# A change to a kernel

A Trainium2 kernel in raw Bass for eight cores. Each change is traced through the code before it is run; then its result is given, and at the end why.

## The inputs

From the reference program:

~~~python
kernel_name = 'mk_seq_preln_d1_jaxref_1024_4bc10d'
def setup_inputs(seed: int = 0):
    np.random.seed(seed)
    _w = jnp.asarray
    def _L0_attn_setup():
        import jax, jax.numpy as jnp
        import numpy as np
        B, T, C = (2, 2048, 1024)
        H, HS = (16, 64)
        key = jax.random.key(seed)
        k1, k2, k3, k4 = jax.random.split(key, 4)
        x = jax.random.normal(k1, (B, T, C), dtype=jnp.float32)
        w_qkv = jax.random.normal(k2, (H, 3 * HS, C), dtype=jnp.float32) * C ** (-0.5)
        w_proj = jax.random.normal(k3, (C, C), dtype=jnp.float32) * C ** (-0.5)
        b_proj = jax.random.normal(k4, (C,), dtype=jnp.float32) * 0.01
        return {'x': x, 'w_qkv': w_qkv, 'w_proj': w_proj, 'b_proj': b_proj}
    _L0_attn_in = _L0_attn_setup()
    def _L0_ffn_setup():
        import jax, jax.numpy as jnp
        import numpy as np
        D_IN, D_HID = (1024, 4096)
        def _ternary(key, shape):
            return jax.random.randint(key, shape, -1, 2).astype(jnp.float32)
        def _tlin(x, w, s):
            return jnp.einsum('bsi,oi->bso', x, w) * s
        key = jax.random.key(seed)
        ks = jax.random.split(key, 12)
        inv = lambda fan: 1.0 / np.sqrt(fan).astype(np.float32)
        return {'x': jax.random.normal(ks[0], (4, 2048, D_IN), dtype=jnp.float32), 'w1_w': _ternary(ks[1], (D_HID, D_IN)), 'w1_s': jax.random.uniform(ks[2], (D_HID,), dtype=jnp.float32) * inv(D_IN), 'w2_w': _ternary(ks[3], (D_HID, D_IN)), 'w2_s': jax.random.uniform(ks[4], (D_HID,), dtype=jnp.float32) * inv(D_IN), 'h1_w': _ternary(ks[5], (D_HID, D_HID)), 'h1_s': jax.random.uniform(ks[6], (D_HID,), dtype=jnp.float32) * inv(D_HID), 'h2_w': _ternary(ks[7], (D_HID, D_HID)), 'h2_s': jax.random.uniform(ks[8], (D_HID,), dtype=jnp.float32) * inv(D_HID), 'w3_w': _ternary(ks[9], (D_IN, D_HID)), 'w3_s': jax.random.uniform(ks[10], (D_IN,), dtype=jnp.float32) * inv(D_HID)}
    _L0_ffn_in = _L0_ffn_setup()
    _d = {
        "L0_attn_x": _L0_attn_in["x"],
        "L0_attn_w_qkv": _L0_attn_in["w_qkv"],
        "L0_attn_w_proj": _L0_attn_in["w_proj"],
        "L0_attn_b_proj": _L0_attn_in["b_proj"],
        "L0_ffn_w1_w": _L0_ffn_in["w1_w"],
        "L0_ffn_w1_s": _L0_ffn_in["w1_s"],
        "L0_ffn_w2_w": _L0_ffn_in["w2_w"],
        "L0_ffn_w2_s": _L0_ffn_in["w2_s"],
        "L0_ffn_h1_w": _L0_ffn_in["h1_w"],
        "L0_ffn_h1_s": _L0_ffn_in["h1_s"],
        "L0_ffn_h2_w": _L0_ffn_in["h2_w"],
        "L0_ffn_h2_s": _L0_ffn_in["h2_s"],
        "L0_ffn_w3_w": _L0_ffn_in["w3_w"],
        "L0_ffn_w3_s": _L0_ffn_in["w3_s"],
    }
    _x0 = _d["L0_attn_x"]
    _d["L0_attn_x"] = jax.random.normal(jax.random.fold_in(jax.random.key(seed), 1), (16, 2048, 1024), dtype=_x0.dtype)
    del _x0
    return _d
~~~

## The kernel

This version passes the check below. Parts that the changes do not touch are left out, as marked.

~~~python
from contextlib import ExitStack
import numpy as np
import concourse.bass as bass
import concourse.mybir as mybir
from concourse.bass_utils import run_bass_kernel_spmd
F32 = mybir.dt.float32
BF16 = mybir.dt.bfloat16
AF = mybir.ActivationFunctionType
ALU = mybir.AluOpType
AX = mybir.AxisListType
def real_cfg():
    return dict(B=2, T=2048, C=1024, H=16, DH=4096, SW=1024)
class Plan:
    def __init__(self, B, T, NHP, NTC, dist):
        NQT, self.NQC = T // 128, T // 512
# ... lines 16 to 46 stand in the diff
                for tt in range(NQC):
                    self.fill += [("q", g + 2, tt), ("k", g + 2, tt)]
            if g // 2 + 1 < G // 2:
# ... lines 50 to 56 stand in the diff
                for i in tiles:
                    lns += [("ln", 1, i), ("la", 1, i)]
            late = []
            tiles = dist(g)
            if tiles:
                late = [("pl", i) for i in tiles[:2]] + [None] * (20 if len(tiles) == 1 else 4)
                for i in tiles:
                    late += [("pb", i)] + [("pj", i, c) for c in range(4)]
                    if i + 2 in tiles:
                        late.append(("pl", i + 2))
                    late += [("pa", i)]
            items = [x for qc in range(NQC) for x in self.main(qc)]
            self.weave(g, items, [side, lns, late])
        while self.late:
            self.value(self.late.pop(0))
        for item in self.norms:
# ... lines 73 to 79 stand in the diff
            self.number[e] = n
            if kind in ("s1", "nt", "tr") or (kind == "pj" and e[2] == 0):
                k = 0 if ended[0] <= ended[1] else 1
                self.slot[e], self.before[e] = k, holder[k]
                holder[k] = e
                ended[k] = len(self.events) if kind == "pj" else at
# ... lines 86 to 93 stand in the diff
        self.events.append(event)
        if kind in ("q", "k", "v") and event[3] == 1:
            self.events.append((kind + "e",) + event[1:3])
        if kind == "nt":
            self.events.append(("nr",) + event[1:])
        if kind == "tr":
            self.events.append(("te", event[1]))
        if kind == "pj" and event[2] == 3:
            self.events.append(("res", event[1]))
    def main(self, qc):
        return [(qc, h, kt) for h in range(2) for kt in range(4 * qc + 4)]
    def qk(self, g, tt):
        return [(kind, g, tt, c) for kind in ("q", "k") for c in range(2)]
    def v(self, vg, tp):
        return [("v", vg, tp, c) for c in range(2)]
    def first_pass(self, g, qc):
        out = [("s1", g, qt, kc) for qt in range(4 * qc, 4 * qc + 4) for kc in range(qc + 1)]
        return out + [("nm", g, qc)]
    def pass_of(self, g):
        parts = [self.first_pass(g, qc) for qc in range(self.NQC)]
# ... lines 114 to 120 stand in the diff
                out.append(("ld", 0, i + 4))
# ... lines 122 to 132 stand in the diff
        pieces = []
        given = 0
        for n, (qc, h, kt) in enumerate(items):
            self.add("s2", g, qc, h, kt)
            self.late.append((g, qc, h, kt))
            for k, stream in enumerate(streams):
                upto = (n + 1) * len(stream) // len(items)
                for item in stream[done[k]:upto]:
                    if item:
                        self.add(*item)
                    if self.norms:
                        self.add(*self.norms.pop(0))
                done[k] = upto
            if pieces:
                self.add(*pieces.pop(0))
            elif given < (n + 1) * spare // len(items) and self.fill:
                unit = self.fill.pop(0)
                given += 1
                self.add(*unit, 0)
                pieces.append(unit + (1,))
            if len(self.late) > 3:
                last = self.value(self.late.pop(0))
                if last:
                    while pieces:
                        self.add(*pieces.pop(0))
                    if self.fill:
                        unit = self.fill.pop(0)
                        self.add(*unit, 0)
                        self.add(*unit, 1)
        while pieces:
            self.add(*pieces.pop(0))
        while self.fill:
            unit = self.fill.pop(0)
            self.add(*unit, 0)
            self.add(*unit, 1)
    def value(self, item):
        g, qc, h, kt = item
        self.add("av", g, qc, h, kt)
        if kt < 4 * qc + 3:
            return False
        while self.norms:
            self.add(*self.norms.pop(0))
        self.add("n0", g, qc, h)
        self.norms += [("n2", g, qc, h)] + [("n3", g, qc)] * h
        return True
def build(cfg):
    B, T, C, H, DH, SW = (cfg[k] for k in ("B", "T", "C", "H", "DH", "SW"))
    NCC, NQT, NQC, NHP, TOK, ND = C // 128, T // 128, T // 512, H // 2, B * T, DH // 128
    G, NSW = B * NHP, TOK // SW
    NTC, TH = SW // 128, SW // 512
# ... lines 183 to 192 left out
    plan = Plan(B, T, NHP, NTC, dist)
    num = plan.number
# ... lines 195 to 197 left out
        return dt(name, shape, F32, kind="ExternalInput").ap()
    x_in = inp("x", [TOK, C])
    wqk_in = inp("wqkT", [NHP, 128, NCC * 256])
    wv_in = inp("wvT", [NHP // 2, 128, NCC * 256])
# ... lines 202 to 209 left out
    ident_in = inp("ident", [128, 128])
    mask_in = inp("mask", [128, 128])
# ... lines 212 to 223 left out
    at = [(base + 31) // 32 * 32]
    def sb(name, n, dtype=BF16):
        a = nc.alloc_sbuf_tensor_at(name, [128, n], dtype, offset=at[0]).ap()
        at[0] = (at[0] + n * (2 if dtype == BF16 else 4) + 31) // 32 * 32
        return a
    ident, mask = sb("ident_s", 128), sb("mask_s", 128)
# ... lines 230 to 244 left out
    QA = [sb(f"QA{k}", T) for k in range(3)]
    QB = [sb("QB0", T)]
    wqk = [sb(f"wqk{k}", NCC * 256) for k in range(2)]
    wv = [sb(f"wv{k}", NCC * 256) for k in range(2)]
    QB += [sb(f"QB{k}", T) for k in range(1, 3)]
    KA, KB = ([sb(f"{n}{k}", T) for k in range(3)] for n in ("KA", "KB"))
    Vb = [sb(f"V{k}", NQT * 2 * 192) for k in range(2)]
    Pt = [sb(f"Pt{k}", 512) for k in range(8)]
    nmz = [sb(f"nmz{k}", 512) for k in range(2)]
# ... lines 254 to 261 left out
    at[0] = phase0
# ... lines 263 to 272 left out
    at[0] = t0
    low = sb("sums_low", (2 * NH - EL) * 512)
    sums.append(sb("sums2", 512, F32))
    assert at[0] <= g0
    at[0] = g0
# ... lines 278 to 281 left out
    at[0] = g0
# ... lines 283 to 296 left out
    ring = [st.enter_context(nc.psum_tensor(f"ring{k}", [128, 1024], F32)).ap() for k in range(2)]
    spair = st.enter_context(nc.psum_tensor("spair", [128, 1024], F32)).ap()
    opair = st.enter_context(nc.psum_tensor("opair", [128, 1024], F32)).ap()
    sps = [spair[:, :512], spair[:, 512:]]
# ... lines 301 to 308 stand in the diff
    s_xa = [sem(f"xa_loaded{k}") for k in range(4)]
    s_st, s_mv = sem("ln_stats"), sem("ln_mean_var")
    s_ve, s_rs, s_ap = sem("ln_var_eps"), sem("ln_rstd"), sem("ln_applied")
    s_xt = [sem(f"xnT_written{k}") for k in range(2)]
    s_tr, s_te = sem("xn_transposed"), sem("xnT_copied")
    s_q, s_k, s_v = sem("q_chunk"), sem("k_chunk"), sem("v_pair")
    s_qe, s_ke, s_ve2 = sem("q_copied"), sem("k_copied"), sem("v_copied")
    s_s1, s_mx, s_nm = sem("scores1"), sem("part_max"), sem("row_max")
    s_nt, s_nr = sem("max_rows"), sem("max_rows_copied")
    s_s2, s_ex, s_av, s_o = sem("scores2"), sem("exp_done"), sem("value_step"), sem("value_done")
    s_n0 = sem("o_copied")
    s_n1, s_rc, s_n2, s_n3 = sem("l_transposed"), sem("l_recip"), sem("r_transposed"), sem("o_normalised")
    s_ot = [sem(f"oT_stored{k}") for k in range(4)]
    s_xb, s_bb = [sem(f"xb_loaded{k}") for k in range(2)], sem("xb_biased")
    s_ol, s_wp = [sem(f"oT_loaded{k}") for k in range(3)], sem("wproj_cast")
    s_xb2 = [sem(f"xb_late_loaded{k}") for k in range(3)]
    s_pj, s_x1 = sem("proj_tile"), sem("x1_ready")
    s_x1s = [sem(f"x1_stored{k}") for k in range(2)]
    s_xs = [sem(f"xn2_stored{k}") for k in range(2)]
    s_x1p = [sem(f"x1_late_stored{k}") for k in range(2)]
    s_xsp = [sem(f"xn2_late_stored{k}") for k in range(2)]
    s_xt2 = [sem(f"xln2_written{k}") for k in range(2)]
    s_wf = [sem(f"wf_loaded{k}") for k in range(3)]
    s_ga, s_gb, s_si, s_hm = sem("w1_group"), sem("w2_group"), sem("silu_done"), sem("h_done")
    s_g, s_ge = sem("h12_group"), sem("h12_gelu")
    s_y, s_ye, s_yt = sem("w3_group"), sem("y_done"), sem("y_transposed")
    s_x2l = [sem(f"x2_loaded{k}") for k in range(2)]
    s_x2, s_out = sem("x2_ready"), sem("out_stored")
    s_ws, s_wss = sem("weight_sums"), sem("weight_sums_stored")
    s_wh = [[sem(f"wf_half_loaded{k}{j}") for j in range(2)] for k in range(3)]
    s_sa, s_sb, s_sc = sem("sum_b11_b22"), sem("sum_b11_b12"), sem("diff_b12_b22")
    s_sd, s_se = sem("diff_b21_b11"), sem("sum_b21_b22")
    s_m, s_pc, s_pa = sem("product"), sem("product_copied"), sem("product_added")
    def psum_free(t, event):
        before = plan.before[event]
        if before is None:
            return
        kind = before[0]
        if kind == "s1":
            t.wait_ge(s_mx, num[before])
        elif kind == "nt":
            t.wait_ge(s_nr, 2 * num["nr", before[1], before[2]])
        elif kind == "tr":
            t.wait_ge(s_te, before[1] + 1)
        elif kind == "pj":
            t.wait_ge(s_x1, before[1] + 1)
        elif kind == "q":
            t.wait_ge(s_qe, 2 * num["qe", before[1], before[2]])
        elif kind == "k":
# ... lines 358 to 363 stand in the diff
        if b == 0:
            t.wait_ge(s_te, last + 1)
            return
        n = (b - 1) * NQT + last + 1
# ... lines 368 to 379 stand in the diff
        for n in range(0, ND, 4):
            casts.append(("w12", w12B[n:n + 4].rearrange("a p n -> (a p) n"),
                          w12_in[n:n + 4].rearrange("a p n -> (a p) n")))
        for name, to, of, count in (("h1", h1B, h1_in, ND), ("h2", h2B, h2_in, ND), ("w3", w3B, w3_in, NCC)):
            for n in range(0, count, 2):
                casts.append((name, to[n:n + 2].rearrange("a p n -> (a p) n"),
                              of[n:n + 2].rearrange("a p n -> (a p) n")))
        early = len(casts)
        started = -1
        given = 0
# ... lines 390 to 400 stand in the diff
            elif e[0] == "ve" and e[2] == 0 and 1 <= e[1] < G // 2 - 1:
                to = e[1] + 1
                p.wait_ge(s_v, num["ve", to - 2, NQT // 2 - 1])
                p.dma_start(out=wv[to % 2], in_=wv_in[to % (NHP // 2)]).then_inc(s_wv[to % 2], 16)
            elif e[0] == "zero":
                set_zero(p, e[1])
            if e[0] == "s2" and e[1] > 0 and e[3:] in ((0, 0), (1, 0)) and e[2] >= NQC - 2:
                part = 2 * (e[2] - NQC + 2) + e[3] + 1
                upto = (4 * (e[1] - 1) + part) * early // (4 * (G - 1))
                if upto > given:
                    p.wait_ge(s_ex, num[e] - 4)
                for name, to, of in casts[given:upto]:
                    p.dma_start(out=to, in_=of, max_dma_last_dim=8192).then_inc(s_cw[name], 16)
# ... lines 414 to 419 stand in the diff
                if n < NQT + 2:
                    p.wait_ge(s_tr, NQT)
                else:
                    p.wait_ge(s_xt[n % 2], 16 * ((n - NQT) // 2))
# ... lines 424 to 430 left out
        for oc in range(ND):
            for q in tiles_after(oc):
# ... lines 433 to 436 left out
                p.wait_ge(s_ap, B * NQT + q + 1)
# ... lines 438 to 444 left out
    def sum_e(p, s, layer, c):
        src = hT if layer == 0 else gT
# ... lines 447 to 451 left out
        else:
            p.wait_ge(s_m, 7 * NH * n - 1)
            p.wait_ge(s_ge, (s * 2 * ND) * TH + 4 * (4 * c + 4))
# ... lines 455 to 467 stand in the diff
            p.wait_ge(s_xb[q % 2], 16 * (q // 2 + 1))
        else:
            p.wait_ge(s_xb2[(q - NA) % 3], 16 * ((q - NA) // 3 + 1))
        p.tensor_tensor(out=xb(q), in0=xb(q), in1=bbc, op=ALU.add).then_inc(s_bb, 1)
    def normalise_row(p, q):
        n = B * NQT + q
        ln_scale(p, n)
        p.wait_ge(s_rs, n + 1)
        if q < 2:
            p.wait_ge(s_xt[q % 2], 16 * ((B - 1) * NQT // 2))
# ... lines 478 to 484 left out
    def ln_scale(p, n):
        p.wait_ge(s_mv, n + 1)
        p.tensor_scalar(out=vare[n % 2], in0=mv[n % 4][:, 1:2], scalar1=1e-5, scalar2=None,
                        op0=ALU.add).then_inc(s_ve, 1)
# ... lines 489 to 492 left out
    def ln_apply(eng, n, src, dst):
        eng.tensor_scalar(out=dst, in0=src, scalar1=mv[n % 4][:, 0:1], scalar2=rstd[n % 2],
                          op0=ALU.subtract, op1=ALU.mult).then_inc(s_ap, 1)
    def scale_out(p, event):
        g, qc = event[1:]
        u = g * NQC + qc
        p.wait_ge(s_n2, num["n2", g, qc, 1])
        p.wait_ge(s_n0, num["n0", g, qc, 1])
# ... lines 501 to 503 left out
    def sync_program(e):
        started = False
        for ev in plan.events:
            if ev[0] == "ld":
                n = ev[1] * NQT + ev[2]
# ... lines 509 to 511 left out
            elif ev[0] == "ln" and not started:
                started = True
                for dst, src in ((identf, ident_in), (w1sv, w1s), (w2sv, w2s), (h1sv, h1s), (h2sv, h2s),
                                 (w3sv, w3s), (bbc, bproj_bc)):
                    e.dma_start(out=dst, in_=src).then_inc(s_constf, 16)
# ... lines 517 to 522 left out
            elif ev[0] == "n3":
                g, qc = ev[1:3]
                u = g * NQC + qc
                e.wait_ge(s_n3, num[ev])
                e.dma_start(out=oT_hbm[g % NHP][:, g // NHP * T + qc * 512: g // NHP * T + qc * 512 + 512],
                            in_=oT[u % 4]).then_inc(s_ot[u % 4], 16)
            elif ev[0] == "pl":
                q = ev[1]
                if q == 0:
                    e.wait_ge(s_ap, B * NQT)
                    for k in range(4):
                        e.wait_ge(s_ot[k], 16 * ((G - NHP) * NQC // 4))
                load_tile(e, q)
            elif ev[0] == "pa":
                q = ev[1]
                store_x1(e, q)
                e.wait_ge(s_ap, B * NQT + q + 1)
                if q == 0:
                    e.wait_ge(s_v, num["ve", (G - NHP) // 2 - 1, NQT // 2 - 1])
                    e.wait_ge(s_k, num["ke", G - NHP - 1, NQC - 1])
# ... lines 543 to 548 left out
        e.wait_ge(s_k, plan.total["ke"])
        e.wait_ge(s_v, plan.total["ve"])
        for s in range(NSW):
            for n in range(W12N):
                if s == 0 and n == 0:
                    e.wait_ge(s_cw["w12"], 16 * (ND // 4))
                if s == 0 and n == 2:
                    e.wait_ge(s_av, plan.total["av"])
# ... lines 557 to 566 left out
                if s == 0 and n == 2:
                    for k in range(4):
                        e.wait_ge(s_ot[k], 16 * (G * NQC // 4))
# ... lines 570 to 577 left out
            for layer, (name, src) in enumerate((("h1", h1B), ("h2", h2B))):
                if s == 0:
                    e.wait_ge(s_cw[name], 16 * (ND // 2))
                for oc in range(ND):
# ... lines 582 to 589 left out
                    e.dma_start(out=wf[nw % 3][:, :ND * 128], in_=src[order(oc)]).then_inc(s_wf[nw % 3], 16)
# ... lines 591 to 647 left out
    def load_xln2(e, s):
# ... lines 649 to 657 left out
        for i in range(NTC):
            q = s * NTC + i
            e.dma_start(out=xln2.rearrange("p (cc x) -> p cc x", x=SW)[:, :, i * 128:(i + 1) * 128],
# ... lines 661 to 683 left out
    def proj_qk(t, kind, g, tt, c):
        b = g // NHP
        if c == 0:
            t.wait_ge(s_wqk[g % 2], 16 * (g // 2 + 1))
            ln_ready(t, b, 4 * tt + 3)
# ... lines 689 to 695 stand in the diff
            m.then_inc(s_q if kind == "q" else s_k, 1)
    def proj_v(t, vg, tp, c):
        b = vg * 2 // NHP
        tok = 2 * tp + c
        if c == 0:
            t.wait_ge(s_wv[vg % 2], 16 * (vg // 2 + 1))
# ... lines 702 to 708 stand in the diff
            m.then_inc(s_v, 1)
    def turn_rows(t, event):
        i = event[1]
        t.wait_ge(s_ap, i + 1)
        psum_free(t, event)
        to = slot(event).bitcast(BF16)
        for cc in range(NCC):
            m = t.transpose(to[:, cc * 128:(cc + 1) * 128], xn[i % 2][:, cc * 128:(cc + 1) * 128], ident)
        m.then_inc(s_tr, 1)
    def scores1(t, event):
        g, qt, kc = event[1:]
        k3 = g % 3
        diag = kc == qt // 4
        w = (qt % 4 + 1) * 128 if diag else 512
        t.wait_ge(s_qe, 2 * num["qe", g, qt // 4])
        t.wait_ge(s_ke, 2 * num["ke", g, qt // 4])
        psum_free(t, event)
        pair = ((QB[k3][64:128], KB[k3][64:128]), (QA[k3][0:64], KA[k3][0:64]))
        for i, (q, k) in enumerate(pair):
# ... lines 728 to 733 stand in the diff
        m.then_inc(s_s1, 1)
    def max_rows(t, event):
        g, qc = event[1:]
        t.wait_ge(s_nm, num["nm", g, qc])
        psum_free(t, event)
        z = nmz[num[event] % 2]
        for j in range(4):
            m = t.matmul(slot(event)[:, j * 128:(j + 1) * 128], z[:, j * 128:(j + 1) * 128], ident,
                         start=True, stop=True)
        m.then_inc(s_nt, 1)
    def scores2(t, event):
        g, qc, h, kt = event[1:]
        n = num[event]
        if kt == 0 and h == 0:
# ... lines 748 to 753 stand in the diff
        m = t.matmul(sps[n % 2][:, :512 - off], k[g % 3][:, kt * 128:(kt + 1) * 128],
                     q[g % 3][:, qc * 512 + off: qc * 512 + 512], start=True, stop=not diag)
        if diag:
            m = t.matmul(sps[n % 2][:, :128], mask, ident, start=False, stop=True)
        m.then_inc(s_s2, 1)
    def values(t, event):
        g, qc, h, kt = event[1:]
        n = num["s2", g, qc, h, kt]
        last = kt == 4 * qc + 3
        off = max(0, kt - 4 * qc) * 128
        if kt == 0:
            if g * NQC + qc > 0:
                before = (g, qc - 1) if qc > 0 else (g - 1, NQC - 1)
                emptied = num["n0", g, qc, 0] if h == 1 else num[("n0",) + before + (1,)]
                t.wait_ge(s_n0, emptied)
                t.wait_ge(s_n1, emptied)
            elif h == 1:
# ... lines 771 to 777 stand in the diff
        m = t.matmul(ops[:, off:512], v, Pt[n % 8][:, :512 - off], start=(kt == 0), stop=last)
        m.then_inc(s_av, 1)
    def proj_piece(t, to, q, c):
        oh, half = c // 2, c % 2
        for cc in range(half * (NCC // 2), (half + 1) * (NCC // 2)):
            m = t.matmul(to[:, oh * 512:(oh + 1) * 512], oTl[q % 3][:, cc * 128:(cc + 1) * 128],
                         wprojS[:, cc * C + oh * 512: cc * C + oh * 512 + 512],
                         start=(cc == 0), stop=(cc == NCC - 1))
# ... lines 786 to 801 left out
    def order(i):
        return i // 2 + i % 2 * NH
    def part_of(src, k, n, d, count=1):
        return src.rearrange("p (d x) -> p d x", x=SW)[:, k * NH + d: k * NH + d + count, n * 512:(n + 1) * 512]
    def sum_of(kind, d, count=1):
        if kind == "a":
            where, d = high, d
        elif kind == "b":
# ... lines 810 to 815 left out
    def strassen_product(t, s, layer, pair, k, w):
        i = PRODUCTS[k]
        src = hT if layer == 0 else gT
# ... lines 819 to 828 left out
        for d in range(NH):
# ... lines 830 to 839 left out
            x = (part_of(src, 1, 1, d) if i == 5 else part_of(src, 0, 0, d) if i == 2 else
                 part_of(src, 0, 1, d) if i == 3 else part_of(src, 1, 0, d) if i == 4 else
                 sum_of({1: "a", 6: "b", 7: "e"}[i], d))
            m = t.matmul(bank(i), w[:, d * 128:(d + 1) * 128], x[:, 0],
                         start=(d == 0), stop=(d == NH - 1))
        m.then_inc(s_m, 1)
# ... lines 846 to 852 stand in the diff
            elif e[0] == "v":
                proj_v(t, *e[1:])
            elif e[0] == "tr":
# ... lines 856 to 858 left out
            elif e[0] == "nt":
                max_rows(t, e)
            elif e[0] == "s2":
# ... lines 862 to 864 left out
            elif e[0] == "pj":
                q, c = e[1:]
                if c == 0:
# ... lines 868 to 870 left out
                    psum_free(t, e)
                proj_piece(t, slot(("pj", q, 0)), q, c)
        t.wait_ge(s_mx, plan.total["s1"])
        t.wait_ge(s_nr, 2 * plan.total["nr"])
        t.wait_ge(s_x1, NA)
        nw, full, halves = 0, [0, 0, 0], [[0, 0], [0, 0], [0, 0]]
        for s in range(NSW):
            for n in range(W12N):
                full[nw % 3] += 1
                t.wait_ge(s_wf[nw % 3], 16 * full[nw % 3])
                for o in range(2):
                    oc = 2 * n + o
                    u = s * ND + oc
                    for th in range(TH):
# ... lines 885 to 887 left out
                        for part in range(2):
                            if u > 0:
                                if part == 0:
# ... lines 891 to 895 left out
                            for cc in range(NCC):
                                w = o * 2 * NCC * 128 + part * NCC * 128 + cc * 128
                                m = t.matmul(fb(2 * part + th), wf[nw % 3][:, w:w + 128],
                                             xln2[:, cc * SW + th * 512: cc * SW + th * 512 + 512],
                                             start=(cc == 0), stop=(cc == NCC - 1))
                            m.then_inc(s_ga if part == 0 else s_gb, 1)
                    if s == 0:
                        for q in tiles_after(oc):
                            t.wait_ge(s_ol[q % 3], 16 * (q // 3 + 1))
                            if q == NA:
                                t.wait_ge(s_ex, plan.total["s2"])
# ... lines 907 to 913 left out
            for layer in range(2):
                src = hT if layer == 0 else gT
# ... lines 916 to 924 left out
                for oc in range(ND):
# ... lines 926 to 933 left out
                    for th in range(TH):
                        if oc >= 2:
                            t.wait_ge(s_ge, (u - 2) * TH + th + 1)
                        for dc in range(ND):
                            m = t.matmul(fb((oc % 2) * 2 + th), wf[nw % 3][:, dc * 128:(dc + 1) * 128],
                                         src[:, dc * SW + th * 512: dc * SW + th * 512 + 512],
# ... lines 940 to 965 left out
    def ln_stats(v, n, src):
        for k in range(NST):
            m = v.bn_stats(stats[n % 2][:, k * 6:(k + 1) * 6], src[:, k * 512:(k + 1) * 512])
# ... lines 969 to 973 left out
    def part_max(v, event):
        g, qt, kc = event[1:]
        qc, j = qt // 4, qt % 4
        w = (j + 1) * 128 if kc == qc else 512
        pm = pmax[(g * NQC + qc) % 2]
        v.wait_ge(s_s1, num[event])
        src = slot(event).rearrange("p (h x) -> p h x", x=512)[:, :, :w]
        v.tensor_reduce(out=pm.rearrange("p (j h k) -> p j h k", h=2, k=4)[:, j, :, kc:kc + 1], in_=src,
                        axis=AX.X, op=ALU.max, negate=True).then_inc(s_mx, 1)
    def row_max(v, event):
        g, qc = event[1:]
# ... lines 985 to 990 stand in the diff
        with nc.allow_low_precision(reason="the row maximum only shifts the exponent"):
            v.tensor_reduce(out=z.unsqueeze(3), in_=pm, axis=AX.X, op=ALU.min, negate=False).then_inc(s_nm, 1)
    def normalise(v, event):
        step, g, qc, h = event
        n = num[event]
        lo, ro = (64, 0) if h == 0 else (0, 64)
        l, o = slice(lo, lo + 64), slice(ro, ro + 64)
        u = g * NQC + qc
        if step == "n0":
            v.wait_ge(s_av, num["av", g, qc, h, 4 * qc + 3])
            v.transpose(lt[o], ops[l]).then_inc(s_n1, 1)
        else:
            v.wait_ge(s_n1, n)
            v.reciprocal(rc[o], lt[o].rearrange("p (j x) -> p j x", x=32)[:, :, 0]).then_inc(s_rc, 1)
            v.wait_ge(s_rc, n)
# ... lines 1006 to 1018 stand in the diff
                v.wait_ge(s_xa[n % 4], 16 * (n // 4 + 1))
                ln_stats(v, n, xa[n % 4])
            elif e[0] == "la" and e[1] == 0:
                n = e[2]
                v.wait_ge(s_rs, n + 1)
# ... lines 1024 to 1031 stand in the diff
                row_max(v, e)
            elif e[0] in ("n0", "n2"):
                normalise(v, e)
            elif e[0] == "res":
                residual(v, e[1], slot(("pj", e[1], 0)))
        for s in range(NSW):
            for oc in range(ND):
                for th in range(TH):
                    n = (s * ND + oc) * TH + th
                    if n == 0 or n == (ND - 4) * TH:
                        v.wait_ge(s_n3, G * NQC)
                        for k in range(4):
                            v.wait_ge(s_ot[k], 16 * (G * NQC // 4))
# ... lines 1045 to 1070 left out
        at = W12N + 2 * n
# ... lines 1072 to 1078 left out
        for i, one, two, op in ((5, a11, a12, ALU.add), (2, a21, a22, ALU.add), (1, a11, a22, ALU.add),
                                (6, a21, a11, ALU.subtract), (7, a12, a22, ALU.subtract)):
# ... lines 1081 to 1087 left out
    def sum_a(v, s, layer, c):
        src, n = (hT, gT)[layer], (s - 1) * 2 + layer
# ... lines 1090 to 1096 left out
        v.tensor_tensor(out=sum_of("a", 4 * c, 4), in0=part_of(src, 0, 0, 4 * c, 4), in1=part_of(src, 1, 1, 4 * c, 4),
                        op=ALU.add).then_inc(s_sa, 1)
    def sum_b(v, s, layer, c):
        src, n = (hT, gT)[layer], (s - 1) * 2 + layer
# ... lines 1101 to 1105 left out
        v.tensor_tensor(out=sum_of("b", 4 * c, 4), in0=part_of(src, 0, 0, 4 * c, 4), in1=part_of(src, 0, 1, 4 * c, 4),
                        op=ALU.add).then_inc(s_sb, 1)
    def diff_c(v, s, layer, c):
        src, n = (hT, gT)[layer], (s - 1) * 2 + layer
        v.wait_ge(s_sb, n * CH + c + 1)
        v.tensor_tensor(out=part_of(src, 0, 1, 4 * c, 4), in0=part_of(src, 0, 1, 4 * c, 4),
                        in1=part_of(src, 1, 1, 4 * c, 4), op=ALU.subtract).then_inc(s_sc, 1)
    def diff_d(v, s, layer, c):
        src, n = (hT, gT)[layer], (s - 1) * 2 + layer
        sum_e(v, s, layer, c)
        v.wait_ge(s_se, n * CH + c + 1)
        v.tensor_tensor(out=part_of(src, 1, 0, 4 * c, 4), in0=part_of(src, 1, 0, 4 * c, 4),
                        in1=part_of(src, 0, 0, 4 * c, 4), op=ALU.subtract).then_inc(s_sd, 1)
# ... lines 1119 to 1153 left out
    def add_product3(v, pairs):
        v.wait_ge(s_pc, 3 * pairs + 2)
        v.tensor_tensor(out=sums[2], in0=bank(5), in1=sums[2], op=ALU.add).then_inc(s_pa, 1)
        v.wait_ge(s_pa, 8 * pairs + 2)
        v.tensor_tensor(out=sums[0], in0=bank(3), in1=sums[0], op=ALU.add).then_inc(s_pa, 1)
    def add_product6(v, pairs):
        v.wait_ge(s_m, 7 * pairs + 5)
        v.wait_ge(s_pa, 8 * pairs + 4)
        v.tensor_tensor(out=sums[0], in0=bank(6), in1=sums[0], op=ALU.add).then_inc(s_pa, 1)
    def add_product7(v, pairs):
        v.wait_ge(s_m, 7 * pairs + 6)
        v.tensor_tensor(out=sums[1], in0=bank(7), in1=sums[1], op=ALU.add).then_inc(s_pa, 1)
    def add_product4(v, pairs):
        v.wait_ge(s_pc, 3 * pairs + 3)
        v.wait_ge(s_pa, 8 * pairs + 6)
        v.tensor_tensor(out=sums[1], in0=sums[2], in1=sums[1], op=ALU.add).then_inc(s_pa, 1)
        v.tensor_tensor(out=sums[2], in0=bank(2), in1=sums[2], op=ALU.add).then_inc(s_pa, 1)
    def final_add(v, f):
# ... lines 1172 to 1175 left out
        v.tensor_tensor(out=cols, in0=(spair if f % 2 == 0 else opair).rearrange("p (i c) -> p i c", c=128)[:, :NTC],
                        in1=cols, op=ALU.add).then_inc(s_x2, 1)
    def residual(v, q, src):
# ... lines 1179 to 1182 left out
        elif q >= NA + 2:
            v.wait_ge(s_x1p[q % 2], 16 * ((q - NA) // 2))
        if q >= 2:
            v.wait_ge(s_ap, B * NQT + q - 1)
# ... lines 1187 to 1192 stand in the diff
                g, tt = e[1:]
                a.wait_ge(s_q, num[e])
# ... lines 1195 to 1210 stand in the diff
                a.copy(xnT[0].rearrange("p (cc x) -> p cc x", x=T)[:, :, i * 128:(i + 1) * 128],
# ... lines 1212 to 1218 stand in the diff
                    a.wait_ge(s_av, num["av", 2 * vg - 3, NQC - 1, 1, NQT - 1])
                a.copy(dst, src).then_inc(s_ve2, 1)
            elif e[0] == "nr":
# ... lines 1222 to 1227 stand in the diff
                g, qc, h = e[1:]
                o = slice(64 * h, 64 * h + 64)
                u = g * NQC + qc
                a.wait_ge(s_av, num["av", g, qc, h, 4 * qc + 3])
                if u >= 2 and h == 0:
                    a.wait_ge(s_n3, u - 1)
                a.copy(oc_[u % 2][o], ops[o]).then_inc(s_n0, 1)
            elif e[0] == "s2":
                g, qc, h, kt = e[1:]
                n = num[e]
                w = 512 - max(0, kt - 4 * qc) * 128
# ... lines 1239 to 1241 left out
                a.activation(out=Pt[n % 8][:, :w], in_=sps[n % 2][:, :w], func=AF.Exp).then_inc(s_ex, 1)
        a.wait_ge(s_constf, 16 * 7)
        a.wait_ge(s_av, plan.total["av"])
        for s in range(NSW):
# ... lines 1246 to 1253 left out
            for layer in range(2):
                dst, scale = (gT, h1sv) if layer == 0 else (hT, h2sv)
                for pair in range(NH if s > 0 else 0):
# ... lines 1257 to 1263 left out
                    a.copy(sums[0], bank(1)).then_inc(s_pc, 1)
                    a.wait_ge(s_m, 7 * pairs + 4)
                    a.wait_ge(s_ge, gelus)
                    a.copy(sums[2], bank(3)).then_inc(s_pc, 1)
                    for added, of, half, th in ((3, 2, 0, 1), (5, 0, 1, 1), (7, 1, 0, 0), (8, 2, 1, 0)):
                        if added == 7:
                            a.wait_ge(s_m, 7 * pairs + 7)
                            a.wait_ge(s_ge, gelus + 1)
                            a.copy(sums[2], bank(4)).then_inc(s_pc, 1)
# ... lines 1273 to 1278 left out
                for i in range(ND):
                    oc = order(i)
                    for th in range(TH):
                        n = (layer * ND + i) * TH + th
                        a.wait_ge(s_g, n + 1)
                        if n == 0:
                            a.wait_ge(s_ap, B * NQT + NT)
# ... lines 1286 to 1306 left out
def make_inputs(cfg, full_inputs):
    B, T, C, H, DH = (cfg[k] for k in ("B", "T", "C", "H", "DH"))
    NCC, NHP, ND = C // 128, H // 2, DH // 128
# ... lines 1310 to 1318 left out
    ident = np.eye(128, dtype=np.float32)
    wqkv = f32("L0_attn_w_qkv").reshape(NHP, 2, 3, 64, NCC, 128)
    wqk = wqkv[:, :, 0:2].transpose(0, 5, 4, 2, 1, 3)
    wv = wqkv[:, :, 2].reshape(NHP // 2, 2, 2, 64, NCC, 128).transpose(0, 5, 4, 1, 2, 3)
    wproj = f32("L0_attn_w_proj").reshape(C, NCC, 128).transpose(2, 1, 0)
    w12 = np.concatenate([blocks(f32("L0_ffn_w1_w")), blocks(f32("L0_ffn_w2_w"))], axis=2)
    common = dict(
        ident=ident, mask=np.triu(np.ones((128, 128), dtype=np.float32), k=1) * -1.0e9,
# ... lines 1327 to 1340 left out
def kernel(L0_attn_x, L0_attn_w_qkv, L0_attn_w_proj, L0_attn_b_proj,
# ... lines 1342 to 1358 left out
    B, T, C = cfg["B"], cfg["T"], cfg["C"]
    outs = [r["out"].reshape(B, T, C) for r in res.results]
    return np.concatenate(outs, axis=0)
~~~

## The check

Each version is built for the chip and then run in the instruction-level simulator with its race detector on. The run must end, and the outputs must be finite and agree with the reference within bounds. A version can fail by a data race, a semaphore race, a deadlock, NaN or inf, wrong values, a read of memory that it has not written, or a refusal by the build. The simulator fills memory that was never written with NaN and refuses most reads of bytes that still belong to an earlier tile.

## Change 1, to the kernel above

~~~diff
--- before.py
+++ after.py
@@ -16,31 +16,16 @@
         NQC = self.NQC
         G = B * NHP
         self.events, self.late, self.norms, self.fill = [], [], [], []
-        for i in range(4):
-            self.add("ld", 0, i)
-        for item in self.prepare(0, NQT):
-            self.add(*item)
-        second = self.pass_of(1)
-        for qc in range(NQC):
-            side = []
-            if qc + 1 < NQC:
-                side += self.prepare(qc + 1, NQT)
-            if qc == NQC - 1:
-                for c in range(1, NQC):
-                    side += self.qk(1, c) + second[c]
-                for c in range(NQC):
-                    side += self.qk(2, c)
-                for tp in range(NQT // 4):
-                    side += self.v(1, tp)
-            elif qc == NQC - 2:
-                side += self.qk(1, 0) + second[0]
-            self.weave(0, self.main(qc), [side])
-        for g in range(1, G):
+        self.opening(NQT)
+        for g in range(G):
             side, lns = [], []
+            if g == 0:
+                side = self.first_pass(0, NQC - 1)
+                side.insert(4, ("nt", 0, NQC - 2))
             if g + 1 < G:
                 for part in self.pass_of(g + 1):
                     side += part
-                side.insert(4, ("nt", g, NQC - 1))
+                side.insert(4 if g else 4 * NQC + 6, ("nt", g, NQC - 1))
             else:
                 side = [None] * 4 + [("nt", g, NQC - 1)] + [None] * 40
             if g + 2 < G:
@@ -50,7 +35,7 @@
                 half = NQT // 4
                 for tp in range(half * (g % 2), half * (g % 2) + half):
                     self.fill.insert(3 * (tp % half) + 2, ("v", g // 2 + 1, tp))
-            if g < NHP - 1 and B > 1:
+            if 0 < g < NHP - 1 and B > 1:
                 each = -(-NQT // (NHP - 3))
                 tiles = range((g - 1) * each, min(g * each, NQT))
                 lns = [("ld", 1, i) for i in tiles]
@@ -73,7 +58,8 @@
             self.add(*item)
         self.number, self.slot, self.before = {}, {}, {}
         last = {}
-        holder, ended = [None, None, None], [0, 0]
+        holder, ended = [None] * 5, [0, 0]
+        units, second = 0, False
         for at, e in enumerate(self.events):
             kind = e[0]
             n = last[kind] = last.get(kind, 0) + 1
@@ -86,8 +72,14 @@
             elif kind == "res":
                 ended[self.slot["pj", e[1], 0]] = at
             elif kind in ("q", "k", "v") and e[3] == 0:
-                self.before[e] = holder[2]
-                holder[2] = e
+                k = 0 if second else units % 3
+                units += 1
+                self.slot[e[:3]], self.before[e] = k, holder[2 + k]
+                holder[2 + k] = e
+            elif kind == "s2":
+                second = True
+                if n <= 2:
+                    self.before[e] = holder[5 - n]
         self.total = last
     def add(self, *event):
         kind = event[0]
@@ -114,7 +106,7 @@
         for qc in range(self.NQC - 1):
             parts[qc + 1].insert(4, ("nt", g, qc))
         return parts
-    def prepare(self, qc, NQT):
+    def rows(self, qc, NQT):
         out = []
         for i in range(4 * qc, 4 * qc + 4):
             if i + 4 < NQT:
@@ -122,11 +114,26 @@
             out.append(("ln", 0, i))
             if i > 4 * qc:
                 out += [("la", 0, i - 1), ("tr", i - 1)]
-        out += [("la", 0, 4 * qc + 3), ("tr", 4 * qc + 3)]
-        if qc < 3:
-            out.append(("zero", qc))
-        return (out + self.qk(0, qc) + self.v(0, 2 * qc) + self.v(0, 2 * qc + 1) + self.first_pass(0, qc)
-                + [("nt", 0, qc)])
+        return out + [("la", 0, 4 * qc + 3), ("tr", 4 * qc + 3)]
+    def opening(self, NQT):
+        for i in range(4):
+            self.add("ld", 0, i)
+        self.add("zero", 0)
+        self.add("zero", 1)
+        for item in self.rows(0, NQT):
+            self.add(*item)
+        for qc in range(self.NQC):
+            units = (self.qk(0, qc) + self.v(0, 2 * qc) + self.qk(1, qc) + self.v(0, 2 * qc + 1))
+            if qc == 1:
+                units.insert(6, ("zero", 2))
+            rows = self.rows(qc + 1, NQT) if qc + 1 < self.NQC else []
+            scores = self.first_pass(0, qc - 1) if qc > 0 else []
+            if qc > 1:
+                scores.insert(4, ("nt", 0, qc - 2))
+            streams = [s for s in (units, rows, scores) if s]
+            order = [((n + 1) / len(s), k, n) for k, s in enumerate(streams) for n in range(len(s))]
+            for _, k, n in sorted(order):
+                self.add(*streams[k][n])
     def weave(self, g, items, streams):
         done = [0] * len(streams)
         spare = max(0, len(self.fill) - 2 * self.NQC)
@@ -301,8 +308,8 @@
     ops, fillb = opair[:, :512], opair[:, 512:]
     def sem(name):
         return st.enter_context(nc.semaphore(name))
-    s_const, s_constf, s_half = sem("const_cast"), sem("const_loaded"), sem("half_set")
-    s_zero, s_one = sem("zeros_set"), sem("ones_set")
+    s_ident, s_mask, s_constf, s_half = sem("ident_cast"), sem("mask_cast"), sem("const_loaded"), sem("half_set")
+    s_zero, s_one, s_vone, s_nmz = sem("zeros_set"), sem("ones_set"), sem("v_ones_set"), sem("nmz_zeroed")
     s_wqk = [sem(f"wqk_loaded{k}") for k in range(2)]
     s_wv = [sem(f"wv_loaded{k}") for k in range(2)]
     s_cw = {n: sem(f"{n}_cast") for n in ("w12", "h1", "h2", "w3")}
@@ -358,6 +365,8 @@
             t.wait_ge(s_ke, 2 * num["ke", before[1], before[2]])
         else:
             t.wait_ge(s_ve2, num["ve", before[1], before[2]])
+    def unit_bank(*unit):
+        return (fillb, sps[0], sps[1])[plan.slot[unit]]
     def slot(event):
         return ring[plan.slot[event]]
     def ln_ready(t, b, last):
@@ -368,12 +377,10 @@
         t.wait_ge(s_xt[0], 16 * ((n + 1) // 2))
         t.wait_ge(s_xt[1], 16 * (n // 2))
     def pool_program(p):
-        p.dma_start(out=ident, in_=ident_in).then_inc(s_const, 16)
-        p.dma_start(out=mask, in_=mask_in).then_inc(s_const, 16)
+        p.dma_start(out=ident, in_=ident_in).then_inc(s_ident, 16)
         p.dma_start(out=wqk[0], in_=wqk_in[0]).then_inc(s_wqk[0], 16)
+        p.dma_start(out=mask, in_=mask_in).then_inc(s_mask, 16)
         p.dma_start(out=wv[0], in_=wv_in[0]).then_inc(s_wv[0], 16)
-        p.dma_start(out=wqk[1], in_=wqk_in[1]).then_inc(s_wqk[1], 16)
-        p.dma_start(out=wv[1], in_=wv_in[1]).then_inc(s_wv[1], 16)
         p.memset(half, -0.5).then_inc(s_half, 1)
         p.wait_ge(s_half, 1)
         casts = []
@@ -390,11 +397,15 @@
         for e in plan.events:
             if e[0] == "s2" and e[1] > started:
                 g = started = e[1]
+                if g == 0:
+                    p.dma_start(out=wv[1], in_=wv_in[1]).then_inc(s_wv[1], 16)
+                    p.wait_ge(s_k, num["ke", 0, NQC - 1])
+                    p.dma_start(out=wqk[0], in_=wqk_in[2 % NHP]).then_inc(s_wqk[0], 16)
                 if g == G - NHP:
                     p.wait_ge(s_k, num["ke", g - 1, NQC - 1])
                     p.wait_ge(s_v, num["ve", g // 2 - 1, NQT // 2 - 1])
                     p.dma_start(out=wprojS, in_=wproj_in, max_dma_last_dim=8192).then_inc(s_wp, 16)
-            elif e[0] == "qe" and e[2] == 0 and 1 <= e[1] < G - 1:
+            elif e[0] == "qe" and e[2] == 0 and 2 <= e[1] < G - 1:
                 to = e[1] + 1
                 p.wait_ge(s_k, num["ke", to - 2, NQC - 1])
                 p.dma_start(out=wqk[to % 2], in_=wqk_in[to % NHP]).then_inc(s_wqk[to % 2], 16)
@@ -414,6 +425,8 @@
                 given = upto
             elif e[0] == "ln":
                 ln_scale(p, e[1] * NQT + e[2])
+                if e[1:] == (0, 1):
+                    p.dma_start(out=wqk[1], in_=wqk_in[1]).then_inc(s_wqk[1], 16)
             elif e[0] == "la" and e[1] > 0:
                 n = e[1] * NQT + e[2]
                 p.wait_ge(s_rs, n + 1)
@@ -455,13 +468,8 @@
         p.tensor_tensor(out=sum_of("e", 4 * c, 4), in0=part_of(src, 1, 0, 4 * c, 4), in1=part_of(src, 1, 1, 4 * c, 4),
                         op=ALU.add).then_inc(s_se, 1)
     def set_zero(p, k):
-        p.memset(QA[k], 0.0)
-        p.memset(QB[k], 0.0)
-        p.memset(KA[k], 0.0)
-        if k == 0:
-            p.memset(nmz[0], 0.0)
-            p.memset(nmz[1], 0.0)
-        p.memset(KB[k], 0.0).then_inc(s_zero, 1)
+        p.memset(QA[k], 0.0).then_inc(s_zero, 1)
+        p.memset(QB[k], 0.0).then_inc(s_zero, 1)
     def add_bias(p, q):
         p.wait_ge(s_constf, 16 * 7)
         if q < NA:
@@ -689,7 +697,7 @@
             psum_free(t, (kind, g, tt, 0))
         part = 0 if kind == "q" else 1
         for cc in range(c * (NCC // 2), (c + 1) * (NCC // 2)):
-            m = t.matmul(fillb, wqk[g % 2][:, cc * 256 + part * 128: cc * 256 + part * 128 + 128],
+            m = t.matmul(unit_bank(kind, g, tt), wqk[g % 2][:, cc * 256 + part * 128: cc * 256 + part * 128 + 128],
                          xnT[b % 2][:, cc * T + tt * 512: cc * T + tt * 512 + 512],
                          start=(cc == 0), stop=(cc == NCC - 1))
         if c == 1:
@@ -702,7 +710,7 @@
             ln_ready(t, b, tok + 1)
             psum_free(t, ("v", vg, tp, 0))
         for cc in range(NCC):
-            m = t.matmul(fillb[:, c * 256: c * 256 + 256],
+            m = t.matmul(unit_bank("v", vg, tp)[:, c * 256: c * 256 + 256],
                          xnT[b % 2][:, cc * T + tok * 128: cc * T + tok * 128 + 128],
                          wv[vg % 2][:, cc * 256:(cc + 1) * 256], start=(cc == 0), stop=(cc == NCC - 1))
         if c == 1:
@@ -728,6 +736,8 @@
             m = t.matmul(slot(event)[:, i * 512: i * 512 + w], q[:, qt * 128:(qt + 1) * 128],
                          k[:, kc * 512: kc * 512 + w], start=True, stop=not diag)
         if diag:
+            if qt == 0 and g == 0:
+                t.wait_ge(s_mask, 16)
             for i in range(2):
                 m = t.matmul(slot(event)[:, i * 512 + w - 128: i * 512 + w], ident, mask,
                              start=False, stop=True)
@@ -748,6 +758,11 @@
             t.wait_ge(s_nr, 2 * num["nr", g, qc])
         if n > 2:
             t.wait_ge(s_ex, n - 2)
+        else:
+            psum_free(t, event)
+        if kt == 0 and qc == 0 and g < 3:
+            t.wait_ge(s_zero, 2 * (g + 1))
+            t.wait_ge(s_one, 2 * (g + 1))
         q, k = (QA, KA) if h == 0 else (QB, KB)
         off = max(0, kt - 4 * qc) * 128
         diag = kt >= 4 * qc
@@ -771,7 +786,7 @@
                 t.wait_ge(s_n0, 1)
                 t.wait_ge(s_n1, 1)
             if g % 2 == 0 and qc == 0 and h == 0:
-                t.wait_ge(s_one, 2)
+                t.wait_ge(s_vone, 2)
             t.wait_ge(s_ve2, num["ve", g // 2, 2 * qc + 1])
         t.wait_ge(s_ex, n)
         v = Vb[g // 2 % 2][:, (kt * 2 + g % 2) * 192 + 64 * h:(kt * 2 + g % 2) * 192 + 64 * h + 128]
@@ -846,7 +861,7 @@
     def fb(i):
         return ring[i // 2][:, i % 2 * 512: i % 2 * 512 + 512]
     def tensor_program(t):
-        t.wait_ge(s_const, 32)
+        t.wait_ge(s_ident, 16)
         for e in plan.events:
             if e[0] in ("q", "k"):
                 proj_qk(t, *e)
@@ -985,6 +1000,8 @@
         n = num[event]
         if n > 2:
             v.wait_ge(s_nt, n - 2)
+        else:
+            v.wait_ge(s_nmz, n)
         v.wait_ge(s_mx, num["s1", g, 4 * qc + 3, qc])
         pm = pmax[(g * NQC + qc) % 2].rearrange("p (j h k) -> p j h k", h=2, k=4)[:, :, :, :qc + 1]
         z = nmz[n % 2].rearrange("p (j x) -> p j x", x=128)[:, :, 0:65:64]
@@ -1006,13 +1023,10 @@
             if u >= 1 and h == 0:
                 v.wait_ge(s_n3, u)
             v.transpose(rt[o], rc[o].unsqueeze(2).broadcast_to([64, 16, 32])).then_inc(s_n2, 1)
-    def set_ones(v, k):
-        v.wait_ge(s_zero, k + 1)
-        v.memset(KA[k][64:65], 1.0)
-        v.memset(KB[k][0:1], 1.0).then_inc(s_one, 1)
     def vector_program(v):
         for k in range(2):
-            v.memset(Vb[k].rearrange("p (a x) -> p a x", x=192)[:, :, 64:128], 1.0).then_inc(s_one, 1)
+            v.memset(nmz[k], 0.0).then_inc(s_nmz, 1)
+            v.memset(Vb[k].rearrange("p (a x) -> p a x", x=192)[:, :, 64:128], 1.0).then_inc(s_vone, 1)
         for e in plan.events:
             if e[0] == "ln":
                 n = e[1] * NQT + e[2]
@@ -1024,8 +1038,6 @@
                 if n >= 2:
                     v.wait_ge(s_tr, n - 1)
                 ln_apply(v, n, xa[n % 4], xn[n % 2])
-            elif e[0] == "zero":
-                set_ones(v, e[1])
             elif e[0] == "s1":
                 part_max(v, e)
             elif e[0] == "nm":
@@ -1187,6 +1199,11 @@
         v.tensor_tensor(out=x1(q), in0=src[:, :C], in1=xb(q), op=ALU.add).then_inc(s_x1, 1)
         v.wait_ge(s_x1, q + 1)
         ln_stats(v, B * NQT + q, x1(q))
+    def set_ones(a, k):
+        if k == 0:
+            a.wait_ge(s_ident, 16)
+        a.copy(KA[k][64:128], ident[64:128, 64:65].broadcast_to([64, T])).then_inc(s_one, 1)
+        a.copy(KB[k][0:64], ident[0:64, 0:1].broadcast_to([64, T])).then_inc(s_one, 1)
     def scalar_program(a):
         for e in plan.events:
             if e[0] == "qe":
@@ -1195,16 +1212,18 @@
                 if g >= 3:
                     a.wait_ge(s_s2, num["s2", g - 3, NQC - 1, 1, NQT - 1])
                 else:
-                    a.wait_ge(s_zero, g + 1)
-                a.mul(QA[g % 3][0:64, tt * 512:(tt + 1) * 512], fillb[0:64], 0.125).then_inc(s_qe, 1)
-                a.mul(QB[g % 3][64:128, tt * 512:(tt + 1) * 512], fillb[64:128], 0.125).then_inc(s_qe, 1)
+                    a.wait_ge(s_zero, 2 * (g + 1))
+                src = unit_bank("q", g, tt)
+                a.mul(QA[g % 3][0:64, tt * 512:(tt + 1) * 512], src[0:64], 0.125).then_inc(s_qe, 1)
+                a.mul(QB[g % 3][64:128, tt * 512:(tt + 1) * 512], src[64:128], 0.125).then_inc(s_qe, 1)
             elif e[0] == "ke":
                 g, tt = e[1:]
                 a.wait_ge(s_k, num[e])
-                if g < 3:
-                    a.wait_ge(s_one, 3 + g)
-                a.copy(KA[g % 3][0:64, tt * 512:(tt + 1) * 512], fillb[0:64]).then_inc(s_ke, 1)
-                a.copy(KB[g % 3][64:128, tt * 512:(tt + 1) * 512], fillb[64:128]).then_inc(s_ke, 1)
+                src = unit_bank("k", g, tt)
+                a.copy(KA[g % 3][0:64, tt * 512:(tt + 1) * 512], src[0:64]).then_inc(s_ke, 1)
+                a.copy(KB[g % 3][64:128, tt * 512:(tt + 1) * 512], src[64:128]).then_inc(s_ke, 1)
+            elif e[0] == "zero":
+                set_ones(a, e[1])
             elif e[0] == "te":
                 i = e[1]
                 a.wait_ge(s_tr, i + 1)
@@ -1212,7 +1231,7 @@
                        slot(("tr", i)).bitcast(BF16)[:, :C].rearrange("p (cc x) -> p cc x", x=128)).then_inc(s_te, 1)
             elif e[0] == "ve":
                 vg, tp = e[1:]
-                src = fillb.rearrange("p (a h d) -> p a h d", h=2, d=64)
+                src = unit_bank("v", vg, tp).rearrange("p (a h d) -> p a h d", h=2, d=64)
                 dst = Vb[vg % 2].rearrange("p (a h d) -> p a h d", h=3, d=64)[:, 4 * tp:4 * tp + 4, 0:3:2, :]
                 a.wait_ge(s_v, num[e])
                 if vg >= 2:
@@ -1222,6 +1241,8 @@
                 g, qc = e[1:]
                 src = slot(("nt", g, qc))
                 a.wait_ge(s_nt, num[e])
+                if g < 3:
+                    a.wait_ge(s_zero, 2 * (g + 1))
                 a.copy(QB[g % 3][0:1, qc * 512:(qc + 1) * 512], src[0:1, 0:512]).then_inc(s_nr, 1)
                 a.copy(QA[g % 3][64:65, qc * 512:(qc + 1) * 512], src[64:65, 0:512]).then_inc(s_nr, 1)
             elif e[0] == "n0":
~~~

### Trace

Step 1. Hunks in order.
- Plan: g=0 joins the general loop after `opening`; side gains `first_pass(0, NQC-1)` and `("nt",0,2)`; `lns` needs `0 < g`.
- Numbering: `holder` grows to 5, units rotate over three banks until the first `s2`, and `before` is set for s2 1 and 2.
- `prepare` becomes `rows` plus `opening`.
- Semaphores: `s_const` splits into `s_ident`/`s_mask`; `s_vone` and `s_nmz` are new.
- `unit_bank` maps slot 0/1/2 to fillb, sps[0], sps[1].
- Pool: the wqk[1], wv[1] and second wqk[0] loads move; `set_zero` clears QA and QB only, with two increments.
- PE: unit banks, a mask wait, s2 waits, a `s_vone` wait.
- DVE: clears nmz; `set_ones` leaves it.
- ACT: `set_ones` writes KA[64:128] and KB[0:64]; `qe`, `ke`, `ve` read `unit_bank`; `nr` waits on `s_zero`.

Step 2. Unit banks. Each opening round has 6 units, 24 in all. Units 0,1,2,3 take slots 0,1,2,0, and unit 3 has `before` = unit 0 through holder[2]. `psum_free` then waits on the copy of that unit, for example `s_qe, 2 * num["qe", ...]`. Is a unit split by another unit? The sort key `((n + 1) / len(s), k, n)` keeps each stream's order, so c=0 and c=1 are adjacent among units. Each `qe`/`ke`/`ve` is appended right after c=1, and ACT looks up the same `slot[e[:3]]`.

Step 3. First s2. n=1 writes `sps[1]`, which is slot 2 and holder[4]; `holder[5 - n]` gives holder[4]. n=2 writes sps[0], slot 1, and 5-2=3 matches. Both reach `psum_free` through the `else`. From n=3 on, `s_ex >= n-2` applies. After the first s2, `k = 0 if second` keeps units on fillb, whose holder[2] is still chained. Ring slots remain indices 0 and 1.

Step 4. Event order and deadlock. Rows 0 precede every round. Round qc needs rows 4qc..4qc+3, streamed in the previous round, and `ln_ready` waits `s_te >= last+1`, so that is met by earlier events. Scores for qc-1 need qe/ke(0,qc-1), also from the previous round. nt(0,0) falls in round 2 and nt(0,1) in round 3, each after its nm.

In weave 0, first_pass(0,3) has 16 s1 and one nm; with nt(0,2) at index 4 it is 18 long. Index 4*4+6=22 puts nt(0,3) after four s1 of pass 1 and before nm(1,0). There are 80 items and a side of 18+1+47=66. Before s2(0,2,..), item 24, 19 side items have been issued, so nt(0,2) is out. Before item 48, 39 are out, so nt(0,3) is out. `s_nr` is therefore always fed by an earlier event.

Step 5. nmz. Order of nm and nt is the same, (0,0),(0,1),(0,2),(0,3),(1,0), so parities agree. nm number 5 waits `s_nt >= 3`, nt(0,2), which is earlier. Now `v.wait_ge(s_nmz, n)`: n=1 writes nmz[1], yet count 1 means only nmz[0] is cleared. Is the second memset ordered? The next line waits `s_mx` for s1 of that chunk, incremented by DVE reductions issued after both memsets. The Trainium skill calls VectorE's queue strict FIFO and says the next op starts after the pipe empties, so that completion covers the memset. n=2 uses nmz[0] with count 2. PE's read follows `s_nm`.

Step 6. K constants. ident column 64 over partitions 64..127 is 1 at 64 and 0 elsewhere, so KA[64:128] becomes a ones row and 63 zero rows. KB[0:64] gets row 0 likewise. KA[0:64] and KB[64:128] come from `ke`, disjoint partitions. Source is SBUF bf16, partitions start at 64 and 0 on both sides, and a step of zero along the free axis is an ordinary read. `a.wait_ge(s_ident, 16)` precedes k=0, and ACT order covers k=1 and 2. PE's full 128-row read in s2 waits `s_one >= 2*(g+1)`: 2, 4, 6, two increments per k.

Step 7. Q zeros. Pool gives 2 per k. `qe` waits 2*(g+1) before overwriting the data rows, `nr` waits the same, and s2 does too. "zero" 2 is in round 1, before any unit of g=2. `scores1` reads only QA[0:64], KA[0:64] and the other halves, all written by qe/ke, so it needs no zeros.

Step 8. Weights. wqk[0] is reloaded at the first s2 after `s_k >= num["ke",0,3]`. The k order is (0,0),(1,0),(0,1),...: (0,3) is number 7, and q(0,3) precedes it on PE. Group 2 waits 32 on s_wqk[0]: the second load. qe(2,0) then loads group 3 into wqk[1] after ke(1,3), number 8; the bound of 2 drops the old duplicate for group 2. wqk[1] is first issued after ln(0,1), before any q(1,0). wv[1] is issued at the first s2, and v(1,..) comes only from the fill after it. ve(1,0) reloads wv[0] after ve(0,7).

Step 9. Remaining coverage. Does g=0 get everything the old side gave? The fill holds q/k(2,0..3) and v(1,0..3), drained at the end of weave 0; g=1 adds v(1,4..7). First use is in g=1 and g=2. `dist(0)` is newly called, and its body is left out; the printed code does not settle it.

Step 10. Mask and V ones. s1(0,0,0) is the first diagonal on PE and waits `s_mask`; s2 follows it in PE order. `s_vone >= 2` means both V memsets are done; `ve` writes the other 64-column thirds. Semaphores grow by three, and roughly 110 are visible against the 256 on the core, of which some are reserved.

Step 11. Weighing. No printed line leaves an unordered access or a cycle. The riskiest new access is s2's first write into sps banks that projection units used, closed by `self.before[e] = holder[5 - n]` with `psum_free(t, event)`. The weakest wait is `s_nmz` at n=1, covered by `s_mx`. The unseen `dist` leaves a small doubt. The forecast is a pass.

Verdict before the run: it passes the check (chance of passing: 88 in 100).

### Result

The version passed the check.

## Why change 1 passed

A near version failed with a data race:

~~~text
RaceCondition: Serialization hazard (Pool instruction with Q7 core 0 writing SBUF partitions 64-79 then Pool instruction with Q7 core 4 writing SBUF partitions 64-79): the earlier instruction is Pool instruction #10 and engine Pool is only synchronized with Pool instructions through #9 when the current instruction issues; two Q7 cores both reading, or both writing, the same 16 SBUF partitions at the same time can corrupt data and hang the Pool engine (seen on trn2 hardware). Make the Pool engine wait for the earlier instruction's completion before it issues the current one.
Earlier instruction:
[cut]
~~~

From that version to this one:

~~~diff
--- before.py
+++ after.py
@@ -80,5 +80,5 @@
                 second = True
                 if n <= 2:
-                    self.before[e] = holder[2 + n]
+                    self.before[e] = holder[5 - n]
         self.total = last
     def add(self, *event):
@@ -120,10 +120,11 @@
             self.add("ld", 0, i)
         self.add("zero", 0)
+        self.add("zero", 1)
         for item in self.rows(0, NQT):
             self.add(*item)
         for qc in range(self.NQC):
             units = (self.qk(0, qc) + self.v(0, 2 * qc) + self.qk(1, qc) + self.v(0, 2 * qc + 1))
-            if qc in (1, 2):
-                units.insert(6, ("zero", qc))
+            if qc == 1:
+                units.insert(6, ("zero", 2))
             rows = self.rows(qc + 1, NQT) if qc + 1 < self.NQC else []
             scores = self.first_pass(0, qc - 1) if qc > 0 else []
@@ -468,6 +469,6 @@
                         op=ALU.add).then_inc(s_se, 1)
     def set_zero(p, k):
-        p.memset(QA[k][64:128], 0.0).then_inc(s_zero, 1)
-        p.memset(QB[k][0:64], 0.0).then_inc(s_zero, 1)
+        p.memset(QA[k], 0.0).then_inc(s_zero, 1)
+        p.memset(QB[k], 0.0).then_inc(s_zero, 1)
     def add_bias(p, q):
         p.wait_ge(s_constf, 16 * 7)
@@ -1211,4 +1212,6 @@
                 if g >= 3:
                     a.wait_ge(s_s2, num["s2", g - 3, NQC - 1, 1, NQT - 1])
+                else:
+                    a.wait_ge(s_zero, 2 * (g + 1))
                 src = unit_bank("q", g, tt)
                 a.mul(QA[g % 3][0:64, tt * 512:(tt + 1) * 512], src[0:64], 0.125).then_inc(s_qe, 1)
~~~

The easiest place to break was the Pool clearing of the Q buffers. The near version issued `p.memset(QA[k][64:128], 0.0)`. Its operand starts at partition 64, so Q7 core 0 writes partitions 64-79. A later Pool instruction starting at partition 0 and spanning all partitions has core 4 on 64-79. The message names exactly that pair of cores; the second instruction is not printed, and is likely a full-height operation such as `ln_scale`'s. `QB[k][0:64]` cannot be it, since it never reaches partition 64. Nothing made Pool wait for the memset in between.

The passing version clears `QA[k]` and `QB[k]` whole. Both operands start at partition 0, so each core keeps the same 16 partitions in these memsets and in the other full-height Pool work.

The whole-buffer clear now overlaps the rows that ACT writes. The `else` arm `a.wait_ge(s_zero, 2 * (g + 1))` orders it: 2, 4, 6 for the first three groups, two increments each. Since qe(1, 0) comes in round 0, `self.add("zero", 1)` moves ahead of the rows, and zero 2 moves from round 2 to round 1.

The deciding rule comes from the message, together with the settled counting of cores from the start partition.

The trace in hindsight. The forecast was right, but the place where the near version broke was never tested: step 7 shows "Pool gives 2 per k" and the ordering against ACT, and asks nothing about which Q7 core writes which partitions.

Step 5 overstates: "says the next op starts after the pipe empties". The VectorE page adds that an op which is not held starts earlier, and that the drain is no data-visibility fence. The order there rests on the wait on `s_mx`, raised by later VectorE work; the page cited does not prove it for the chip.

Recounted and right: 24 units, 66 side items over 80, 19 and 39 issued, ke(0,3) seventh, three more semaphores.

Step 9 rested on the left-out `dist`; the pass settles that doubt for the checker.

To carry over. When a Pool memset is narrowed or widened in partitions, map its Q7 cores from the operand's start partition and compare them with the other Pool instructions that have no wait for the earlier instruction's completion between. If a clear is widened over rows another engine writes, check that this writer waits for it and that the clear is issued early enough.
